# A change to a kernel

A Trainium2 kernel in raw Bass. Each change is traced through the code before it is run; then its result is given, and at the end why.

## The inputs

From the reference program:

~~~python
kernel_name = 'mk_xattn_ffn_d4_seqx_r4_b75f92'
~~~

The reference program's inputs, by name, type and shape:

~~~text
x: float32 [4, 512, 256]
ctx_1024: float32 [4, 1601, 256]
L0_xattn_wq_w: float32 [256, 256]
L0_xattn_wk_w: float32 [256, 256]
L0_xattn_wv_w: float32 [256, 256]
L0_xattn_dense_w: float32 [256, 256]
L0_xattn_wq_b: float32 [256]
L0_xattn_wk_b: float32 [256]
L0_xattn_wv_b: float32 [256]
L0_xattn_dense_b: float32 [256]
L0_ffn_Wg: float32 [256, 8]
L0_ffn_We: float32 [8, 256, 256]
L0_ffn_be: float32 [8, 256]
L1_xattn_Wq: float32 [256, 256]
L1_xattn_bq: float32 [256]
L1_xattn_Wk: float32 [256, 256]
L1_xattn_bk: float32 [256]
L1_xattn_Wv: float32 [256, 256]
L1_xattn_bv: float32 [256]
L1_xattn_Wo: float32 [256, 256]
L1_xattn_bo: float32 [256]
L1_ffn_W_router: float32 [256, 4]
L1_ffn_W1: float32 [4, 256, 1024]
L1_ffn_b1: float32 [4, 1024]
L1_ffn_Wo: float32 [1024, 256]
L1_ffn_bo: float32 [256]
L1_ffn_ln_gamma: float32 [256]
L1_ffn_ln_beta: float32 [256]
L2_xattn_Wq: float32 [256, 256]
L2_xattn_Wk: float32 [256, 256]
L2_xattn_Wv: float32 [256, 256]
L2_xattn_Wo: float32 [256, 256]
L2_ffn_w_shared_in: float32 [256, 512]
L2_ffn_w_shared_out: float32 [256, 256]
L2_ffn_w1_shared: float32 [256, 512]
L2_ffn_w2: float32 [8, 256, 256]
L2_ffn_w_gate: float32 [256, 8]
L2_ffn_gate_bias: float32 [8]
L3_xattn_Wq: float32 [256, 256]
L3_xattn_bq: float32 [256]
L3_xattn_Wk: float32 [256, 256]
L3_xattn_bk: float32 [256]
L3_xattn_Wv: float32 [256, 256]
L3_xattn_bv: float32 [256]
L3_xattn_Wo: float32 [256, 256]
L3_xattn_bo: float32 [256]
L3_ffn_W1: float32 [256, 128]
L3_ffn_b1: float32 [128]
L3_ffn_W2: float32 [128, 16]
L3_ffn_b2: float32 [16]
L3_ffn_Wg1: float32 [256, 128]
L3_ffn_bg1: float32 [128]
L3_ffn_Wg2: float32 [128, 1]
L3_ffn_bg2: float32 [1]
L3_ffn_expert_scales: float32 [16, 256]
L3_ffn_expert_biases: float32 [16, 256]
~~~

## The kernel

This version passes the check below. Parts that the changes do not touch are left out, as marked.

~~~python
from collections import Counter
from contextlib import ExitStack
import numpy as np
import concourse.bass as bass
from concourse import mybir
F32 = mybir.dt.float32
F32R = mybir.dt.float32r
BF16 = mybir.dt.bfloat16
I32 = mybir.dt.int32
U32 = mybir.dt.uint32
ALU = mybir.AluOpType
ACT = mybir.ActivationFunctionType
AX = mybir.AxisListType
P = 128
BATCH, SEQ, DM = 4, 512, 256
# ... lines 16 to 19 left out
KC = DM // P
# ... lines 21 to 23 left out
GROUPS = HEADS // GROUP
UNITS = BATCH * GROUPS
KEY_CHUNKS = [(k, min(P, CTX - k)) for k in range(0, CTX, P)]
KEY_BLOCKS = [(k, min(BANK, CTX - k)) for k in range(0, CTX, BANK)]
# ... lines 28 to 46 left out
FC = SEQ // P
# ... lines 48 to 60 left out
        self.sem, self.n = sem, 0
# ... lines 62 to 83 left out
    def sem(self, name):
        if name not in self.sems:
            self.sems[name] = self.top.enter_context(self.nc.semaphore(name))
        return self.sems[name]
    def sbuf(self, scope, name, shape, dt=F32):
        self.names += 1
        return scope.enter_context(self.nc.sbuf_tensor(f"{name}_{self.names}", shape, dt))
# ... lines 91 to 102 left out
    def at(self, step, j=0):
        return self.visit[step + (("bank", j),)]
    def filled(self, k):
        return self.sem(f"filled{k}")
# ... lines 107 to 114 left out
def spread(steps, begin, end):
    return [(begin + (i + 0.5) * (end - begin) / len(steps), step) for i, step in enumerate(steps)]
def in_order(placed):
    return [step for _, _, step in sorted((place, n, step) for n, (place, step) in enumerate(placed)) if step[0] != "idle"]
# ... lines 119 to 124 left out
def mm(e, dst, pairs, tile_position=None):
    for i, (lhsT, rhs) in enumerate(pairs):
        if tile_position is None:
            last = e.matmul(dst, lhsT, rhs, start=i == 0, stop=i == len(pairs) - 1)
        else:
            last = e.matmul(dst, lhsT, rhs, start=i == 0, stop=i == len(pairs) - 1, tile_position=tile_position)
    return last
def mm3(e, dst, items):
# ... lines 133 to 135 left out
    return mm(e, dst, passes)
# ... lines 137 to 142 left out
def x_final(c, f, b):
    if f < 0:
        return c.sem(f"x_in{b}"), 16
    if f == 3:
        return c.sem("f1_added"), c.nth["f1_add", f, b]
    if f == 7:
        return c.sem("f3_added"), c.nth["f3_row", f, 4 * b + 3]
    last = {0: ("proj", f, b, 3), 1: ("f0_biases", f, 4 * b + 3), 2: ("l1_proj", f, b, 2), 4: ("proj", f, b, 3),
            5: ("f2_routed", f, 4 * b + 3, E2 // 2 - 1), 6: ("proj", f, b, 3)}[f]
    k, v = c.at(last)
    return c.drained(k), v
# ... lines 154 to 166 left out
class Norm:
    def __init__(self, c):
        self.c = c
    def steps(self, f, b):
        return [("n_stats", f, b, i) for i in range(4)] + [
            ("n_power", f, b), ("n_root", f, b), ("n_rows", f, b, 0), ("n_rows", f, b, 2), ("idle",),
            ("n_turn", f, b, 0), ("n_turn", f, b, 2)]
# ... lines 174 to 205 left out
    def vector(self, e, step):
# ... lines 207 to 211 left out
        if kind == "n_stats":
            i = step[3]
            if i == 0:
                e.wait_ge(*x_final(c, f - 1, b))
# ... lines 216 to 251 left out
class Attention:
    def __init__(self, c, norm, f, tag, softmax, biased, after=None):
        self.c, self.norm, self.f, self.tag, self.softmax, self.biased, self.after = c, norm, f, tag, softmax, biased, after
# ... lines 255 to 267 left out
    def work(self, sc, mine):
# ... lines 269 to 284 left out
        if self.after:
            self.after.share(self)
# ... lines 287 to 291 left out
    def value_steps(self, b, begin, end):
        return [("values", self.f, b, i) for i in range(begin, end)]
    def cycle_steps(self, u, i):
# ... lines 295 to 299 left out
        steps = []
# ... lines 301 to 311 left out
        if self.softmax and u + 1 < UNITS:
# ... lines 313 to 317 left out
    def cycle_maxima(self, u, i):
# ... lines 319 to 321 left out
        return self.max_steps(ahead)[first:first + (5 if i < 6 else 2)] if ahead < UNITS else []
    def slot_steps(self, u, i):
        f, (b, g) = self.f, divmod(u, GROUPS)
        keys = [self.key_steps(b + 1, cc) for cc in range(KC)]
        steps = [("turn_acc", f, u - 1)] if self.softmax and u and i == 2 else []
# ... lines 327 to 331 left out
        elif g == 1:
            if i < 2 and b:
                steps += [("proj", f, b - 1, t) for t in (2 * i, 2 * i + 1)]
            if i >= 3 and b + 1 < BATCH:
                steps += [self.query_steps(b + 1)[0:1], self.query_steps(b + 1)[1:2], keys[0][0:1], keys[0][1:2]][i - 3]
        elif g == 2 and i < 4 and b + 1 < BATCH:
            steps += [keys[0][2:4], keys[1][0:1], keys[1][1:2], keys[1][2:4]][i]
        elif g == 3 and i > 1 and b + 1 < BATCH:
            steps += self.value_steps(b + 1, *((0, 1), (1, 3), (3, 4), (4, 6), (6, 7))[i - 2])
        others = {(0, 5): ("ctx", f, b + 1), (2, 1): ("half", f, 4 * b + 4, 0), (2, 4): ("half", f, 4 * b + 4, 1)}
        if (g, i) in others and b + 1 < BATCH:
            steps.append(others[g, i])
        return steps
    def behind_maxima(self, step):
        return self.softmax and step[2:4] >= (UNITS - 2, 10)
    def max_steps(self, u):
        return [("max", self.f, u, p, qt, i) for p in range(HALVES) for qt in range(SEQ // P) for i in range(MAX_SPLIT)]
    def plan(self, mine):
        c, f, softmax = self.c, self.f, self.softmax
        self.acc = 3 if softmax else 6
        if softmax:
            scores = misc = turns = first_values = Ring(0, 1, 2)
            maxima, prelude, tail = Ring(4, 6), Ring(4, 5, 6, 7), Ring(0, 1, 2, 4, 5, 6, 7)
        else:
            scores, misc, turns, first_values = Ring(0, 2, 4), Ring(7), Ring(0, 1, 2), Ring(7, 3)
            maxima, prelude = None, Ring(3, 4, 5, 7)
        ring, placed = {}, []
        def put(steps, begin, end, banks=None):
            ring.update(dict.fromkeys(steps, banks))
            placed.extend(spread(steps, begin, end))
        if 0 in mine:
            put(self.norm.steps(f, 0)[:8], -3.7, -3.6)
            put(self.norm.steps(f, 0)[9:], -2.45, -2.4, turns)
        for b in mine:
            if b:
                put(self.norm.steps(f, b), GROUPS * (b - 1) + 0.05, GROUPS * (b - 1) + 0.9, misc)
        put(self.key_steps(0, 0), -3.5, -2.5, prelude)
        put(self.query_steps(0)[:1], -2.35, -2.3, prelude)
        put([("half", f, 0, 0)], -2.28, -2.28)
        put(self.query_steps(0)[1:], -2.25, -2.2, prelude)
        put(self.key_steps(0, 1), -2, -1.6, prelude)
        put([("half", f, 0, 1)], -1.25, -1.25)
        for i, step in enumerate(self.value_steps(0, 0, 7)):
            at = -1.5 + 0.5 * (i // 3) + 0.01 * (i % 3)
            put([step], at, at, first_values)
        put([("warm", f)], -0.29, -0.29)
        if softmax:
            put([("ones", f, 1)], -1.5, -1.5)
            put([("ones", f, 2)], -1.1, -1.1)
            put(self.max_steps(0) + [("max_close", f, 0)], -1.2, -0.2, maxima)
            put(self.max_steps(1)[:2], -0.2, -0.15, maxima)
            put([("max_turn", f, 0)], -0.14, -0.14, misc)
            put(self.max_steps(1)[2:7], -0.13, 0, maxima)
        put([("unit", f, 1)], -1.1, -1.1)
        if self.biased:
            put([("fold", f)], -0.22, -0.22, misc)
        for u in range(UNITS):
            steps = [step for i in range(7) for step in self.cycle_steps(u, i)]
            put(steps, u, u + 1, misc)
# ... lines 391 to 394 left out
            if u + 2 < UNITS and (u + 2) % GROUPS:
                put([("unit", f, u + 2)], u + 0.02, u + 0.02)
        for b in range(BATCH):
            first = b * GROUPS
            if self.biased:
# ... lines 400 to 408 stand in the diff
        if softmax:
            put([("turn_acc", f, UNITS - 1)] + [("turn_ctx", f, BATCH - 1, t0) for t0 in (0, 2)], UNITS + 0.1, UNITS + 0.2, misc)
        put([("proj", f, BATCH - 1, t) for t in range(4)], UNITS + 0.3, UNITS + 0.4, misc)
        self.order = in_order(placed)
        one_bank = ("keys", "query", "values", "proj", "fold", "turn_acc", "turn_ctx", "max", "max_turn", "n_turn", "scores")
        one_bank += self.after.BANKED if self.after else ()
        self.exp_n, self.split_n, self.beside, seconds, last_max, n = {}, {}, {}, set(), {}, 0
        for step in self.order:
# ... lines 417 to 429 left out
            if kind in ("keys", "query"):
                kind = "early" if self.early(step) else "late"
                c.count[kind] += 1
                self.split_n[step] = c.count[kind]
    def load(self, e, first):
# ... lines 435 to 443 left out
        if first:
            for b in range(1, BATCH):
# ... lines 446 to 461 left out
    def load_context(self, e, b):
        c = self.c
        src = c.I["ctxT"][:, b, :].rearrange("(k p) s -> p k s", p=P)
        for n, (k0, kn) in enumerate(KEY_BLOCKS):
            e.dma_start(self.ctxT[:, :, k0:k0 + kn], src[:, :, k0:k0 + kn]).then_inc(c.sem(f"ctx_in{n}"), 16)
# ... lines 467 to 470 left out
    def unit_in(self, u, p):
        b, g = divmod(u, GROUPS)
        if g == 0:
            return self.c.sem(f"half_in{p}"), 16 * LOADS * (BATCH * self.past + b + 1)
        of_slot = [v for v in range(UNITS) if v % GROUPS and v % 3 == u % 3]
# ... lines 476 to 484 left out
    def tensor(self, e):
        c, f, softmax, norm = self.c, self.f, self.softmax, self.norm
        rows = STACK if softmax else PART_ROWS
        for step in self.order:
# ... lines 489 to 494 left out
            if kind == "keys":
                _, _, b, cc, n = step
                k0, kn = KEY_BLOCKS[n]
                if b == cc == n == 0:
                    self.wait_key_weights(e)
                if cc == 0:
                    e.wait_ge(c.sem(f"ctx_in{n}"), 16 * (BATCH * self.past + b + 1))
                mm(e, bank[:, 0:kn], [(self.wk[:, q, cc * P:(cc + 1) * P], self.ctxT[:, q, k0:k0 + kn])
                                      for q in range(KC)]).then_inc(c.filled(k), 1)
            elif kind == "query":
# ... lines 505 to 509 left out
                mm(e, bank, [(self.wq[:, q, cc * P:(cc + 1) * P], c.hT[:, q, rows_of(b)])
                             for q in range(KC)]).then_inc(c.filled(k), 1)
            elif kind == "values":
# ... lines 513 to 515 left out
                for n in range(len(KEY_BLOCKS) if i == 0 else 0):
                    e.wait_ge(c.sem(f"ctx_in{n}"), 16 * (BATCH * self.past + b + 1))
                k0, kn = KEY_CHUNKS[i]
                mm(e, bank[0:kn, 0:DM], [(self.ctxT[:, q, k0:k0 + kn], self.wv[:, q, :])
                                         for q in range(KC)]).then_inc(c.filled(k), 1)
            elif kind == "max":
# ... lines 522 to 528 left out
                for j in range(2):
                    at = slice(64 * j, 64 * j + PART_ROWS)
                    t = mm(e, c.bank(k + j)[:, 0:MAX_WIDTH], [(self.qst[u % 3][at, p, qt * P:(qt + 1) * P],
# ... lines 532 to 538 left out
            elif kind == "scores":
                _, _, u, kc, h0 = step
                k0, kn = KEY_CHUNKS[kc]
# ... lines 542 to 551 left out
                for h in range(h0, h0 + self.wide):
                    at = slice(64 * (h % 2), 64 * (h % 2) + rows)
                    t = mm(e, c.bank(k + h - h0)[0:kn, :], [(self.kst[u % 3][at, h // 2, k0:k0 + kn],
# ... lines 555 to 574 left out
            elif kind == "fold":
                e.wait_ge(c.sem("bv_spread"), c.nth[step])
                mm(e, bank[:, 0:DM], [(self.accs[:, q * P:(q + 1) * P], self.wo[:, q, :]) for q in range(KC)]).then_inc(c.filled(k), 1)
# ... lines 578 to 583 left out
            elif kind == "turn_ctx":
                _, _, b, t0 = step
                k0, v0 = c.at(("turn_acc", f, 4 * b + 3))
                e.wait_ge(c.drained(k0), v0)
                for j in range(2):
                    for q in range(KC):
                        at = (KC * j + q) * P
                        t = e.transpose(bank[:, at:at + P], self.crow[:, t0 + j, q * P:(q + 1) * P], c.ident[:, :])
                t.then_inc(c.filled(k), 1)
            elif kind == "proj":
                _, _, b, t = step
                if softmax:
                    k0, v0 = c.at(("turn_ctx", f, b, t - t % 2))
                    e.wait_ge(c.drained(k0), v0)
                elif t == 0:
                    e.wait_ge(c.sem("evacuated"), c.nth["evacuate", f, 4 * b + 3])
                left = self.cT if softmax else self.ctxn[b % 2]
                mm(e, bank[:, 0:DM], [(left[:, g, t * P:(t + 1) * P], self.wo[:, g, :])
                                      for g in range(left.shape[1])]).then_inc(c.filled(k), 1)
            elif self.after and self.after.owns(step):
                self.after.tensor_step(e, step)
            else:
                norm.tensor(e, step)
    def scalar(self, e):
        c, f, softmax, norm = self.c, self.f, self.softmax, self.norm
        for step in self.order:
            kind = step[0]
            if kind in ("keys", "query"):
                (k, v), (raw, hi, bias) = c.at(step), self.split_of(step)
                if not (softmax or self.early(step)):
# ... lines 614 to 622 left out
                if self.early(step):
# ... lines 624 to 659 left out
            elif kind == "turn_ctx":
                _, _, b, t0 = step
                k, v = c.at(step)
                if b and t0 == 0:
                    k0, v0 = c.at(("proj", f, b - 1, 3))
                    e.wait_ge(c.filled(k0), v0)
                e.wait_ge(c.filled(k), v)
                src = c.bank(k).rearrange("p (t q n) -> p q t n", q=KC, n=P)
                e.activation(self.cT[:, :, t0 * P:(t0 + 2) * P].rearrange("p q (t n) -> p q t n", n=P), src,
# ... lines 669 to 681 left out
        _, _, b, i = step
# ... lines 683 to 686 left out
        _, _, b, i = step
# ... lines 688 to 691 left out
    def split_of(self, step):
        if step[0] == "keys":
            _, _, b, cc, n = step
            k0, kn = KEY_BLOCKS[n]
# ... lines 696 to 700 left out
    def early(self, step):
# ... lines 702 to 709 left out
    def vector(self, e):
        c, f, softmax, norm = self.c, self.f, self.softmax, self.norm
        e.memset(c.bank(self.acc), 0.0).then_inc(c.sem("acc_zeroed"), 1)
        for step in self.order:
# ... lines 714 to 770 left out
            elif kind == "turn_acc":
# ... lines 772 to 774 left out
                if b and g == 0:
                    k0, v0 = c.at(("turn_ctx", f, b - 1, 2))
                    e.wait_ge(c.filled(k0), v0)
# ... lines 778 to 787 left out
            elif kind == "proj":
# ... lines 789 to 793 left out
                else:
                    e.wait_ge(*x_final(c, f - 1, b))
# ... lines 796 to 802 left out
        c, f, softmax, norm = self.c, self.f, self.softmax, self.norm
# ... lines 804 to 841 left out
    def wait_place(self, e, u):
        if u >= 3:
            e.wait_ge(*self.last_scores(u - 3))
        elif self.softmax:
            e.wait_ge(self.c.sem(f"ones{u}"), (0, 6).index(self.f) + 1)
# ... lines 847 to 887 left out
class Gates:
# ... lines 889 to 913 left out
    def vector(self, e, step):
# ... lines 915 to 942 left out
        elif kind == "g_hot":
            e.wait_ge(*self.last[g])
            e.wait_ge(c.sem(f"iota_made{self.f}"), 1)
            for i, o in enumerate(self.hot):
# ... lines 947 to 952 left out
    def weigh(self, e, g, weight):
        c, ts = self.c, tiles_of(g)
        e.wait_ge(*self.last[g])
        for i, o in enumerate(self.hot):
# ... lines 957 to 960 left out
    def logits(self, e, step, norm, w):
        c, _, g = self.c, *step[1:]
# ... lines 963 to 967 left out
        for i in range(4):
            t = 4 * g + i
            last = mm(e, c.bank(k)[:, i * n:(i + 1) * n], [(c.hT[:, q, t * P:(t + 1) * P], w[:, q, :]) for q in range(KC)])
# ... lines 971 to 981 left out
        self.c, self.f, self.norm = c, f, norm
# ... lines 983 to 998 left out
class FeedForward0:
    def __init__(self, c, norm, f):
        self.c, self.norm, self.f = c, norm, f
# ... lines 1002 to 1014 left out
    def work(self, sc, mine):
# ... lines 1016 to 1020 left out
        ring, placed = Ring(*range(8)), [(-0.14, ("f0_we", f))]
        for g in range(BATCH):
            ready = self.norm.steps(f, g) if g in mine else []
            ready += [("logits", f, g), ("h_split", f, g)] + self.gates.softmax_steps(g) + self.gates.largest_steps(g)
            ready += [("f0_shares", f, g), ("f0_weigh", f, g), ("idle",), ("f0_turn", f, g)]
# ... lines 1026 to 1028 left out
            placed += spread(ready, g - 0.9, g - 0.15) + spread(main, g, g + 1)
            if g + 1 < BATCH:
                placed += spread(self.norm.steps(f + 1, g)[:6], g + 1.1, g + 1.9)
        self.order = in_order(placed)
        for step in self.order:
            c.number(step, ring if step[0] in ("logits", "f0_turn", "f0_experts", "f0_biases", "n_turn") else None)
    def tensor(self, e):
        c, f, gates = self.c, self.f, self.gates
        for step in self.order:
# ... lines 1038 to 1057 left out
            elif kind == "f0_biases":
                t = step[2]
                k, v = c.at(step)
                if t % 4 == 0:
                    k0, v0 = c.at(("f0_turn", f, t // 4))
                    e.wait_ge(c.drained(k0), v0)
                if v > 1:
                    e.wait_ge(c.drained(k), v - 1)
                mm(e, c.bank(k)[:, 0:DM], [(self.dT[:, t * P:(t + 1) * P], self.be[:, :])]).then_inc(c.filled(k), 1)
# ... lines 1067 to 1071 left out
    def scalar(self, e):
        c, f = self.c, self.f
        for step in self.order:
# ... lines 1075 to 1097 left out
    def vector(self, e):
        c, f, gates, norm = self.c, self.f, self.gates, self.norm
        for step in self.order:
# ... lines 1101 to 1150 left out
    def gpsimd(self, e):
        self.gates.make_iota(e)
        for step in self.order:
# ... lines 1154 to 1161 left out
class Autocorrelation:
# ... lines 1163 to 1165 left out
        self.c, self.norm, self.f = c, norm, f
    def place(self, sc):
# ... lines 1168 to 1171 left out
        self.fwd, self.inv = c.sbuf(sc, "fwd", [P, FC, SEQ]), c.sbuf(sc, "inv", [P, FC, SEQ])
# ... lines 1173 to 1176 left out
    def load(self, e, first):
# ... lines 1178 to 1181 left out
        load_weight(e, self.inv, I["idft"], w_in)
# ... lines 1183 to 1186 left out
    def wait_weights(self, e):
        e.wait_ge(self.c.sem("l1_weights_in"), 160)
    def work(self, sc, mine):
        c, f, half = self.c, self.f, self.HALF
        self.ctx = [c.sbuf(sc, "ctx", [P, KC, SEQ]) for _ in range(BATCH)]
# ... lines 1192 to 1200 stand in the diff
            return [c.sbuf(sc, name, shape, dt) for _ in range(2)]
        self.corr, self.kern = both("corr", [half, SEQ]), both("kern", [half, SEQ])
        self.top8, self.idx, self.idxf = both("top8", [half, 8]), both("idx", [half, 8], U32), both("idxf", [half, 8])
        self.neg, self.tot, self.wts = both("neg", [half, 1]), both("tot", [half, 1]), both("wts", [half, 8])
        self.kernT = both("kernT", [P, FC, half])
# ... lines 1206 to 1228 stand in the diff
        for step in self.order:
            c.number(step, ring if step[0] in banked else None)
    def spectrum_steps(self, name, b):
        return [("l1_spec", self.f, name, b, f0) for f0 in (0, 2)]
    def columns(self, n):
# ... lines 1234 to 1240 left out
    def tensor(self, e):
        c, f, half = self.c, self.f, self.HALF
        for step in self.order:
            kind = step[0]
            if kind in ("l1_crow", "l1_dft", "l1_spec", "l1_corr", "l1_kturn", "l1_kspec", "l1_time", "l1_proj"):
# ... lines 1246 to 1249 left out
            if kind == "l1_crow":
                _, _, b, t0 = step
                e.wait_ge(c.sem(f"l1_ctx_in{b}"), 16)
                for j in range(2):
                    for q in range(KC):
                        at = (KC * j + q) * P
                        t = e.transpose(bank[:, at:at + P], self.ctx[b][:, q, (t0 + j) * P:(t0 + j + 1) * P], c.ident[:, :])
                t.then_inc(c.filled(k), 1)
            elif kind == "l1_dft":
# ... lines 1259 to 1261 left out
                if src == "h":
                    e.wait_ge(c.sem("l1_rows_made"), c.nth["l1_rows", f, b])
                else:
                    for t0 in (0, 2):
                        e.wait_ge(*self.made(("l1_crow", f, b, t0)))
                rows = (self.hrows if src == "h" else self.crows)[b % 2]
                mm(e, bank, [(rows[:, q, i * P:(i + 1) * P], self.fwd[:, q, :]) for q in range(FC)]).then_inc(c.filled(k), 1)
            elif kind == "l1_spec":
# ... lines 1270 to 1273 left out
                for j in range(2):
                    at = (f0 + j) * P
                    t = mm(e, bank[:, j * DM:(j + 1) * DM], [(src[:, q, at:at + P], self.w[name][:, q, :]) for q in range(KC)])
                t.then_inc(c.filled(k), 1)
            elif kind == "l1_corr":
# ... lines 1279 to 1281 left out
                mm(e, bank[0:half, :], [(re[:, 0, at], self.inv[:, 0, :]), (re[:, 1, at], self.inv[:, 1, :]),
                                        (im[:, 0, at], self.inv[:, 2, :]), (im[:, 1, at], self.inv[:, 3, :])]).then_inc(c.filled(k), 1)
            elif kind == "l1_kturn":
                n = step[2]
                e.wait_ge(c.sem("l1_kern"), n + 1)
                for q in range(FC):
                    t = e.transpose(bank[:, q * half:(q + 1) * half], self.kern[n][:, q * P:(q + 1) * P], c.ident[0:half, 0:half])
                t.then_inc(c.filled(k), 1)
            elif kind == "l1_kspec":
                n = step[2]
                e.wait_ge(*self.made(("l1_kturn", f, n)))
                for j in range(FC):
                    t = mm(e, bank[:, j * half:(j + 1) * half], [(self.fwd[:, q, j * P:(j + 1) * P], self.kernT[n][:, q, :])
                                                                 for q in range(FC)])
                t.then_inc(c.filled(k), 1)
# ... lines 1297 to 1303 stand in the diff
                for i in range(KC):
                    e.wait_ge(*self.made(("l1_time", f, b, i)))
                for j in range(2):
                    q0 = (t0 + j) * P
                    t = mm(e, bank[:, j * DM:(j + 1) * DM], [(self.turned[b % 2][:, q, q0:q0 + P], self.w["o"][:, q, :])
                                                             for q in range(KC)])
# ... lines 1310 to 1312 left out
    def spectrum(self, name, b):
        return self.vf[b] if name == "v" else self.freq["qk".index(name)]
    def scalar(self, e):
        c, f = self.c, self.f
        for step in self.order:
            kind = step[0]
            if kind == "l1_crow":
                _, _, b, t0 = step
# ... lines 1321 to 1324 left out
                e.activation(self.crows[b % 2][:, t0:t0 + 2, :].rearrange("p t d -> p (t d)"), c.bank(k),
# ... lines 1326 to 1347 left out
            elif kind == "l1_kturn":
# ... lines 1349 to 1351 left out
                e.activation(self.kernT[n][:, :, :].rearrange("p t n -> p (t n)"), c.bank(k)[:, 0:FC * self.HALF],
                             ACT.Copy).then_inc(c.drained(k), 1)
            elif kind == "l1_time":
                _, _, b, i = step
                k, v = c.at(step)
                e.wait_ge(*self.seen(("l1_proj", f, b - 2, 2) if b >= 2 else ("l1_spec", f, "q", b + 2, 2)))
# ... lines 1358 to 1361 left out
    def vector(self, e):
        c, f = self.c, self.f
        for step in self.order:
            kind = step[0]
            if kind == "l1_rows":
# ... lines 1367 to 1386 left out
            elif kind == "l1_prod":
# ... lines 1388 to 1408 left out
            elif kind == "l1_kspec":
                at = self.columns(step[2])
                k, v = c.at(step)
                view = c.bank(k)[:, 0:FC * self.HALF].rearrange("p (f n) -> p f n", n=self.HALF)
# ... lines 1413 to 1420 left out
            elif kind == "l1_out":
                self.delay(e, step)
            elif kind == "l1_proj":
                _, _, b, t0 = step
                k, v = c.at(step)
                rows = c.x[:, 4 * b + t0:4 * b + t0 + 2, :].rearrange("p t d -> p (t d)")
                e.wait_ge(c.sem("l1_biased"), c.nth["l1_bias", f, b])
# ... lines 1428 to 1431 left out
    def correlate(self, e, b):
# ... lines 1433 to 1437 left out
        for i, (qo, ko) in enumerate(self.PRODUCTS):
            p = self.prod[i % 2]
            if i >= 2:
                e.wait_ge(c.dve.sem, read[i - 2])
            elif b:
                e.wait_ge(c.sem("l1_crossed"), b)
            t = e.tensor_tensor(p[:, :, :], self.freq[0][:, qo:qo + 2, :], self.freq[1][:, ko:ko + 2, :], ALU.mult)
# ... lines 1445 to 1454 left out
            else:
                t.then_inc(c.sem("l1_crossed"), 1)
    def cross_spectrum(self, e, n):
        c, at = self.c, self.columns(n)
        re, qiki, im, qikr = (t[:, :, at] for t in self.cross)
        re0, qiki0, im0, hold = self.cross[0][0:1, 0, at], self.cross[1][0:1, 0, at], self.cross[2][0:1, 0, at], self.hold[:, at]
        e.wait_ge(c.sem("l1_crossed"), 2 * n + 2)
# ... lines 1462 to 1487 left out
        self.last = c.dve.count(e.tensor_scalar(wts[:, 0:TOP], wts[:, 0:TOP], tot[:, 0:1], None, ALU.mult))
    def delay(self, e, step):
        c, (_, f, b, i) = self.c, step
        e.wait_ge(c.sem("l1_delays"), b // 2 + 1)
        for f0 in (0, 2):
# ... lines 1493 to 1503 stand in the diff
                per_head = by[:, i, b * HEADS:(b + 1) * HEADS].unsqueeze(2).to_broadcast([P, HEADS, DH])
                a = c.dve.count(e.tensor_tensor(p[:, n, :].rearrange("p (h d) -> p h d", d=DH),
                                                vf[:, v, :].rearrange("p (h d) -> p h d", d=DH), per_head, ALU.mult))
            e.wait_ge(c.dve.sem, a)
            s = e.tensor_tensor(o[:, row, :], p1[:, n, :], p2[:, n, :], op)
        s.then_inc(c.sem("l1_out_made"), 1)
    def gpsimd(self, e):
# ... lines 1511 to 1514 left out
        for step in self.order:
            if step[0] == "l1_bias":
# ... lines 1517 to 1519 left out
                e.wait_ge(c.sem("l1_rows_made"), c.nth["l1_rows", f, b])
# ... lines 1521 to 1524 left out
    def sync(self, e):
        c = self.c
        for b in range(BATCH):
            e.dma_start(self.ctx[b][:, :, :],
                        c.I["ctxT"][:, b, 0:SEQ].rearrange("(k p) s -> p k s", p=P)).then_inc(c.sem(f"l1_ctx_in{b}"), 16)
class FeedForward1:
    PIECES = 1 + IC
    def __init__(self, c, norm, f):
        self.c, self.norm, self.f = c, norm, f
# ... lines 1534 to 1562 left out
    def work(self, sc, mine):
# ... lines 1564 to 1577 left out
        placed = [((-0.45, -0.4, 0.01)[n] if n < 3 else 0.09 * (n - 2), ("f1_piece", f, n)) for n in range(self.PIECES)]
        for g in range(BATCH):
            ready = self.norm.steps(f, g) if g in mine else []
            ready += [("logits", f, g)] + self.gates.largest_steps(g) + [("idle",), ("f1_turn", f, g), ("f1_half", f, g)]
            placed += spread(ready, g - 0.95, g - 0.35)
            placed += spread([("f1_expert", f, g, ex) for ex in range(E1)], g - 0.25, g - 0.2)
            placed += spread([("f1_first", f, g, i) for i in range(IC)], g, g + 0.75)
            placed += spread([("f1_second", f, g, i) for i in range(4)], g + 0.8, g + 1)
            placed.append((g + 0.4, ("f1_residual", f, g)))
            placed += spread([("f1_power", f, g), ("f1_root", f, g), ("f1_scale", f, g), ("idle",), ("f1_add", f, g)],
                             g + 1.05, g + 1.25)
            if g + 1 < BATCH:
                placed += spread(self.norm.steps(f + 1, g), g + 1.3, g + 1.7)
        self.order = in_order(placed)
        ring = Ring(*range(8))
        banked = ("logits", "f1_turn", "f1_expert", "f1_first", "f1_second", "n_turn")
        for step in self.order:
# ... lines 1595 to 1601 left out
    def tensor(self, e):
        c, f, gates = self.c, self.f, self.gates
        for step in self.order:
# ... lines 1605 to 1616 left out
            elif kind == "f1_expert":
# ... lines 1618 to 1620 left out
                mm(e, bank, [(self.pickb[:, ex, :], self.hotb[g % 2][:, :])]).then_inc(c.filled(k), 1)
            elif kind == "f1_first":
# ... lines 1623 to 1628 left out
                for ex in range(E1):
                    if i == 0:
                        for j, pair in enumerate(passes):
# ... lines 1632 to 1637 left out
                for j, pair in enumerate(passes):
                    t = e.matmul(bank, *pair, start=i > 0 and j == 0, stop=j == len(passes) - 1)
                t.then_inc(c.filled(k), 1)
            elif kind == "f1_second":
# ... lines 1642 to 1644 left out
                mm(e, bank[:, 0:DM], [(self.inner[:, j, i * P:(i + 1) * P], self.wo[:, j, :])
# ... lines 1646 to 1648 left out
    def scalar(self, e):
        c, f = self.c, self.f
        for step in self.order:
# ... lines 1652 to 1682 left out
    def vector(self, e):
        c, f, gates, norm = self.c, self.f, self.gates, self.norm
        low = c.dve.count(e.memset(gates.v[:, :, :], -3.4e38))
        for step in self.order:
# ... lines 1687 to 1725 left out
            elif kind == "f1_residual":
# ... lines 1727 to 1729 left out
                e.wait_ge(*x_final(c, f - 1, g))
# ... lines 1731 to 1821 left out
class FeedForward2:
    def __init__(self, c, norm, f):
        self.c, self.norm, self.f = c, norm, f
# ... lines 1825 to 1842 left out
    def work(self, sc, mine):
# ... lines 1844 to 1850 left out
        self.parts = [(name, k, slice(None)) for name in ("wsi", "w1", "wso") for k in range(KC)]
        self.parts += [("w2", k, slice(at, at + 2)) for k in range(KC) for at in range(0, E2, 2)]
        ring, placed = Ring(*range(8)), [(-0.14, ("f2_split", f))]
        for g in range(BATCH):
# ... lines 1855 to 1860 left out
            placed += spread(ready, g - 0.9, g - 0.15) + spread(main, g, g + 1)
            if g + 1 < BATCH:
                placed += spread(self.norm.steps(f + 1, g), g + 1.1, g + 1.9)
        self.order = in_order(placed)
        banked = ("logits", "f2_hidden", "f2_shared", "f2_routed", "n_turn")
        for step in self.order:
# ... lines 1867 to 1876 left out
    def tensor(self, e):
        c, f, gates = self.c, self.f, self.gates
        for step in self.order:
# ... lines 1880 to 1914 left out
    def scalar(self, e):
        c, f = self.c, self.f
        for step in self.order:
            kind = step[0]
            if kind == "f2_split":
                e.wait_ge(c.sem("f2_hidden_in"), 32)
                for name, q, part in self.parts:
# ... lines 1922 to 1926 left out
            elif kind == "f2_hidden":
# ... lines 1928 to 1934 left out
                if g >= 2:
                    k0, v0 = c.at(("f2_routed", f, 4 * (g - 2) + 3, E2 // 2 - 1))
                    e.wait_ge(c.filled(k0), v0)
# ... lines 1938 to 1942 left out
    def split_lo(self, e, k, sem):
        for n, (name, q, part) in enumerate(self.parts):
# ... lines 1945 to 1949 left out
    def vector(self, e):
        c, f, gates, norm = self.c, self.f, self.gates, self.norm
        for step in self.order:
# ... lines 1953 to 1972 left out
            elif kind == "f2_shared":
                t = step[2]
                k, v = c.at(step)
                if t % 4 == 0:
                    e.wait_ge(*x_final(c, f - 1, t // 4))
# ... lines 1978 to 2000 left out
    def gpsimd(self, e):
        c, f = self.c, self.f
        self.gates.make_iota(e)
        for step in self.order:
# ... lines 2005 to 2019 left out
class FeedForward3:
# ... lines 2021 to 2023 left out
        self.c, self.norm, self.f, self.rows_normed = c, norm, f, {}
    def place(self, sc):
# ... lines 2026 to 2033 left out
        self.places = c.sbuf(sc, "places", [P, self.STACKED])
# ... lines 2035 to 2045 left out
        for at in (0, self.LOW):
# ... lines 2047 to 2050 left out
    def prepare(self, e):
        c, low = self.c, self.LOW
        self.gates.make_iota(e)
        a = c.pool.count(e.memset(self.places[:, :], -1.0))
        e.wait_ge(c.sem(f"iota_made{self.f}"), 1)
        e.wait_ge(c.pool.sem, a)
        e.tensor_copy(self.places[:, 0:E3], self.gates.iota[:, :])
        e.tensor_copy(self.places[:, low:low + E3], self.gates.iota[:, :]).then_inc(c.sem("f3_places"), 1)
# ... lines 2059 to 2067 left out
    def batch_steps(self, g):
        f = self.f
        ready = [("f3_hidden", f, g, 0), ("f3_hidden", f, g, 1), ("f3_scores", f, g, 0), ("f3_scores", f, g, 1),
                 ("f3_rows", f, g)] + self.gates.softmax_steps(g) + self.gates.largest_steps(g)[:2]
        return ready + [("f3_hot", f, g), ("idle",), ("f3_turn", f, g), ("idle",)] + [("f3_row", f, t) for t in range(4 * g, 4 * g + 4)]
    def share(self, attention):
        place, rows, hot = attention.ctxT[:, :, :].rearrange("p k s -> p (k s)"), 4 * DM, 4 * self.STACKED
        self.left = ("values", attention.f, BATCH - 1, LAST_KC)
        self.loaded = attention.unit_in(UNITS - 1, 0)
        self.early = [place[:, i * SEQ:(i + 1) * SEQ] for i in range(2)] + [
            attention.qp.hi[0:self.STACKED, 0, :], place[:, 2 * SEQ:2 * SEQ + rows].rearrange("p (t d) -> p t d", d=DM),
            place[:, 2 * SEQ + rows:2 * SEQ + rows + hot].rearrange("p (t e) -> p t e", t=4)]
    def work(self, sc, mine):
        c, f = self.c, self.f
# ... lines 2082 to 2099 stand in the diff
    def tensor_step(self, e, step):
        c, f, gates, kind = self.c, self.f, self.gates, step[0]
        if kind in ("f3_hidden", "f3_scores", "f3_row"):
            k, v = c.at(step)
            if v > 1:
                e.wait_ge(c.drained(k), v - 1)
        if kind == "f3_hidden":
# ... lines 2107 to 2112 left out
            mm(e, c.bank(k), [(w[:, q, :], c.hT[:, q, rows_of(g)]) for q in range(KC)]).then_inc(c.filled(k), 1)
        elif kind == "f3_scores":
            _, _, g, j = step
            k0, v0 = c.at(("f3_hidden", f, g, j))
            e.wait_ge(c.drained(k0), v0)
            src, w, n = self.buffers(g)[j], (self.w2, self.wg2)[j], (E3, 1)[j]
            for i in range(4):
                t = mm(e, c.bank(k)[:, i * n:(i + 1) * n], [(src[:, i * P:(i + 1) * P], w[:, 0, :])])
            t.then_inc(c.filled(k), 1)
        elif kind == "f3_turn":
# ... lines 2123 to 2129 left out
        elif kind == "f3_row":
            t = step[2]
            k0, v0 = c.at(("f3_turn", f, t // 4))
            e.wait_ge(c.drained(k0), v0)
            if t == 0:
                e.wait_ge(c.sem("f3_split"), 1)
            mm(e, c.bank(k), [(self.buffers(t // 4)[2][:, t % 4 * P:(t % 4 + 1) * P], self.scale_bias[:, :])]).then_inc(c.filled(k), 1)
    def tensor(self, e):
        for step in self.order:
            self.tensor_step(e, step) if self.owns(step) else self.norm.tensor(e, step)
    def scalar_step(self, e, step):
        c, f, kind = self.c, self.f, step[0]
        if kind == "f3_hidden":
            _, _, g, j = step
            k, v = c.at(step)
            if g == j == 0:
# ... lines 2146 to 2152 stand in the diff
        elif kind == "f3_scores" and step[3] == 1:
            k, v = c.at(step)
            e.wait_ge(c.filled(k), v)
            e.activation(self.gate[:, tiles_of(step[2])], c.bank(k)[:, 0:4], ACT.Exp, scale=-1.0,
                         bias=self.minus_bg2[:, 0:1]).then_inc(c.drained(k), 1)
        elif kind == "f3_turn":
            g = step[2]
# ... lines 2160 to 2168 stand in the diff
            self.gates.scalar(e, step)
    def scalar(self, e):
        for step in self.order:
            self.scalar_step(e, step) if self.owns(step) else self.norm.scalar(e, step)
    def vector_step(self, e, step):
        c, f, gates, kind = self.c, self.f, self.gates, step[0]
        if kind == "f3_scores":
# ... lines 2176 to 2185 left out
            else:
                k0, v0 = c.at(("f3_scores", f, g, 0))
                e.wait_ge(c.drained(k), v)
                a = c.dve.count(e.tensor_scalar(gate, gate, 1.0, None, ALU.add))
                e.wait_ge(c.dve.sem, a)
                a = c.dve.count(e.reciprocal(gate, gate))
                e.wait_ge(c.drained(k0), v0)
                e.wait_ge(c.dve.sem, a)
                a = c.dve.count(e.tensor_tensor(rows, rows, over(gate, E3), ALU.mult))
# ... lines 2195 to 2205 stand in the diff
                a = c.dve.count(e.tensor_scalar(self.buffers(g)[3][:, i, :], c.x[:, t, :], c.meanvar[:, t, 0:1],
                                                c.rstd[:, t:t + 1], ALU.subtract, ALU.mult))
            self.rows_normed[g] = a
        elif kind == "f3_hot":
# ... lines 2210 to 2218 stand in the diff
            t = step[2]
            k, v = c.at(step)
            h = self.buffers(t // 4)[3][:, t % 4, :]
            e.wait_ge(c.dve.sem, self.rows_normed[t // 4])
            e.wait_ge(c.filled(k), v)
# ... lines 2224 to 2227 left out
    def vector(self, e):
        for step in self.order:
            self.vector_step(e, step) if self.owns(step) else self.norm.vector(e, step)
    def gpsimd_step(self, e, step):
        if step[0] == "f3_row":
# ... lines 2233 to 2236 left out
    def gpsimd(self, e):
        for step in self.order:
# ... lines 2239 to 2241 left out
class Phases:
    ENGINES = ("tensor", "vector", "scalar", "gpsimd")
    def __init__(self, c):
        self.c, norm = c, Norm(c)
# ... lines 2246 to 2248 left out
        self.all.append(self.all[6].after)
    def place(self):
        for chain in CHAINS:
            scopes = {f: ExitStack() for f in chain}
            for f in chain[::-1]:
                self.all[f].place(scopes[f])
            for f in chain:
                with ExitStack() as working:
                    self.all[f].work(working, range(BATCH) if f == 0 else [BATCH - 1])
# ... lines 2258 to 2267 left out
    def vector(self, e):
        for f, phase in enumerate(self.all):
# ... lines 2270 to 2272 left out
    def scalar(self, e):
        for f, phase in enumerate(self.all):
# ... lines 2275 to 2277 left out
    def gpsimd(self, e):
# ... lines 2279 to 2284 left out
        for chain in CHAINS:
            self.wait_left(e, chain[0])
            for f in chain:
                if f in (0, 2, 4, 6):
                    self.all[f].zero(e)
            for f in chain:
# ... lines 2291 to 2293 left out
    def sync(self, e):
        c = self.c
        for chain in CHAINS:
            self.wait_left(e, chain[0])
            for n, f in enumerate(chain):
                if n:
                    self.wait_loaded(e, chain[n - 1])
                self.all[f].load(e, f == 0)
            for f in chain:
# ... lines 2303 to 2305 left out
        for b in range(BATCH):
            e.wait_ge(*x_final(c, LAST_PHASE, b))
            e.dma_start(c.out[b].rearrange("(t p) d -> p t d", p=P), c.x[:, 4 * b:4 * b + 4, :]).then_inc(c.sem(f"store{b}"), 16)
        for b in range(BATCH):
# ... lines 2310 to 2332 left out
def dft_tables():
# ... lines 2334 to 2341 left out
    inv = np.concatenate([(np.cos(angle) * weight).T, (-np.sin(angle) * weight).T], 0)
    inv[half] = nyquist / n
    return fwd.astype(np.float32), inv.astype(np.float32)
# ... lines 2345 to 2355 left out
def kernel(**inputs):
# ... lines 2357 to 2370 left out
    out = nc.dram_tensor("out_dram", (BATCH, SEQ, DM), F32, kind="ExternalOutput").ap()
# ... lines 2372 to 2374 left out
~~~

## The check

Each version is built for the chip and then run in the instruction-level simulator with its race detector on. The run must end, and the outputs must be finite and agree with the reference within bounds. A version can fail by a data race, a semaphore race, a deadlock, NaN or inf, wrong values, a read of memory that it has not written, or a refusal by the build. The simulator fills memory that was never written with NaN and refuses most reads of bytes that still belong to an earlier tile. The race detector takes semaphore waits and drains, with what follows from them, as order. Queue order serves between TensorE's matmuls and transposes, except in the row-tile case below; on another engine it does not order a compute instruction's write after an earlier compute instruction's read, whatever the distance. It also counts as data races, when nothing orders them, two engines on one PSUM bank and 32-partition quadrant, reads included; two matmuls from different row tiles of one tiling mode into one bank and quadrant; and two Pool instructions in which different Q7 cores both read or both write the same 16 partitions, the cores being counted from each operand's start partition. A wait on an engine's compute instruction covers its earlier compute instructions. Most reads of SBUF or PSUM bytes last written under another tensor's name are refused, padding included.

## Change 1, to the kernel above

~~~diff
--- before.py
+++ after.py
@@ -400,9 +400,8 @@
                 put([("bias", f, b)], first + 0.6, first + 0.6)
             if b + 1 < BATCH and self.after:
                 put(self.norm.steps(f + 1, b), first + GROUPS + 1.9, first + GROUPS + 3.2, misc)
-                if b < 2:
-                    begin, end = ((-1.28, -0.65), (-0.6, 0.25))[b]
-                    put(self.after.batch_steps(b), UNITS + begin, UNITS + end, misc)
+                if b == 0:
+                    put(self.after.batch_steps(0), UNITS - 0.98, UNITS - 0.1, misc)
             elif b + 1 < BATCH:
                 put(self.norm.steps(f + 1, b), first + GROUPS + 1.9, min(first + GROUPS + 3.2, UNITS - 0.02), misc)
         put([("pv", f, UNITS - 1, LAST_KC), ("evacuate", f, UNITS - 1)], UNITS, UNITS)
@@ -1192,9 +1191,9 @@
         self.iota_i, self.iota = c.sbuf(sc, "iota_i", [P, SEQ], I32), c.sbuf(sc, "iota", [P, SEQ])
         self.hrows, self.crows = ([c.sbuf(sc, name, [P, FC, DM]) for _ in range(2)] for name in ("hrows", "crows"))
         self.turned = [c.sbuf(sc, "turned", [P, KC, SEQ]) for _ in range(2)]
-        self.freq = [c.sbuf(sc, "freq", [P, FC, DM]) for _ in range(2)]
+        self.freq, self.delayed = ([c.sbuf(sc, name, [P, FC, DM]) for _ in range(2)] for name in ("freq", "delayed"))
         self.vf = [c.sbuf(sc, "vf", [P, FC, DM]) for _ in range(BATCH)]
-        self.prod = [c.sbuf(sc, "prod", [P, 2, DM]) for _ in range(2)]
+        self.prod, self.parts = ([c.sbuf(sc, name, [P, 2, DM]) for _ in range(2)] for name in ("prod", "parts"))
         self.cross = [c.sbuf(sc, "cross", [P, 2, NB]) for _ in range(4)]
         self.hold = c.sbuf(sc, "hold", [1, NB])
         def both(name, shape, dt=F32):
@@ -1206,23 +1205,28 @@
         self.cr, self.ci, self.cr2 = (c.sbuf(sc, name, [P, 2, NB]) for name in ("cr", "ci", "cr2"))
         placed = []
         for b in mine:
-            placed += spread(self.norm.steps(f, b)[:6], b - 1, b - 0.1)
+            placed += spread(self.norm.steps(f, b)[:6], 0.02, 0.9)
         for b in range(BATCH):
-            placed += spread([("l1_crow", f, b, 0), ("l1_rows", f, b), ("l1_crow", f, b, 2)], b - 0.3, b + 0.05)
+            at = max(b - 0.6, -0.1)
+            placed += [(at, ("l1_rows", f, b))]
+            placed += spread([("l1_crow", f, b, t0) for t0 in (0, 2)], b - 0.12 if b else 0.3, b - 0.05 if b else 0.34)
             placed += spread([("l1_dft", f, src, b, i) for src in "hc" for i in range(KC)] + self.spectrum_steps("q", b)
-                             + self.spectrum_steps("k", b) + [("l1_prod", f, b)], b + 0.05, b + 1)
-        placed += [(BATCH + 0.5 * b - 0.1, ("l1_bias", f, b)) for b in range(BATCH)]
-        for n in range(2):
+                             + self.spectrum_steps("k", b) + [("l1_prod", f, b)], b, b + 0.98)
+            placed += [(BATCH + 0.1 * b, ("l1_bias", f, b))]
+        for n, at in enumerate((2, 4)):
             chain = [("l1_cross", f, n), ("l1_corr", f, n)] + [("l1_term", f, n, i) for i in range(TOP)]
-            at = 2 * n + 2
-            placed += spread(chain + [("idle",), ("l1_kturn", f, n), ("idle",), ("l1_kspec", f, n)], at, at + 1.7 - 0.1 * n)
-        for b, at in enumerate((3.3, 3.7, 4.02, 4.9)):
-            placed += spread(self.spectrum_steps("v", b), at, at + 0.2)
-        for b, at in enumerate((4.3, 5.1, 5.9, 6.5)):
-            placed += spread([("l1_out", f, b, i) for i in range(2)], at - 0.3, at - 0.02)
-            placed += spread([("l1_time", f, b, i) for i in range(KC)] + [("l1_proj", f, b, t0) for t0 in (0, 2)], at, at + 0.5)
-            if b + 1 < BATCH:
-                placed += spread(self.norm.steps(f + 1, b), at + 0.6, at + 1.3)
+            places = (2.02, 2.1, 2.2, 2.3, 2.4, 2.5, 2.6, 2.7) if n == 0 else (4.0, 4.12, 4.2, 4.21, 4.22, 4.23, 4.24, 4.25)
+            placed += zip(places, chain)
+            placed += [(2.8, ("l1_kturn", f, n)), (2.95, ("l1_kspec", f, n))] if n == 0 else [
+                (4.5, ("l1_kturn", f, n)), (4.6, ("l1_kspec", f, n))]
+        for b, at in enumerate((2.97, 3.27, 4.02, 4.75)):
+            placed += spread(self.spectrum_steps("v", b), at, at + 0.02)
+        for b, at in enumerate((3.3, 3.5, 4.77, 4.9)):
+            placed += spread([("l1_out", f, b, i) for i in range(2)], at, at + 0.1)
+        for b, places in enumerate(((4.3, 4.32, 4.4, 4.42), (4.55, 4.65, 4.7, 4.72), (5.1, 5.12, 5.3, 5.32), (5.2, 5.22, 5.4, 5.42))):
+            placed += zip(places, [("l1_time", f, b, i) for i in range(KC)] + [("l1_proj", f, b, t0) for t0 in (0, 2)])
+        for b, at in enumerate((5.0, 5.15, 5.42)):
+            placed += spread(self.norm.steps(f + 1, b), at, at + 0.3)
         self.order = in_order(placed)
         ring = Ring(*range(8))
         banked = ("l1_crow", "l1_dft", "l1_spec", "l1_corr", "l1_kturn", "l1_kspec", "l1_time", "l1_proj", "n_turn")
@@ -1297,7 +1301,7 @@
             elif kind == "l1_time":
                 _, _, b, i = step
                 e.wait_ge(c.sem("l1_out_made"), c.nth["l1_out", f, b, 1])
-                mm(e, bank, [(self.freq[b % 2][:, q, i * P:(i + 1) * P], self.inv[:, q, :])
+                mm(e, bank, [(self.delayed[b % 2][:, q, i * P:(i + 1) * P], self.inv[:, q, :])
                              for q in range(FC)]).then_inc(c.filled(k), 1)
             elif kind == "l1_proj":
                 _, _, b, t0 = step
@@ -1493,11 +1497,9 @@
             e.wait_ge(*self.made(("l1_spec", f, "v", b, f0)))
         if c.nth[step] > 1:
             e.wait_ge(c.sem("l1_out_made"), c.nth[step] - 1)
-        else:
-            e.wait_ge(c.sem("l1_crossed"), BATCH)
         if b >= 2:
             e.wait_ge(*self.seen(("l1_time", f, b - 2, KC - 1)))
-        o, vf, (p1, p2) = self.freq[b % 2], self.vf[b], self.prod
+        o, vf, (p1, p2) = self.delayed[b % 2], self.vf[b], self.parts
         for n, (v1, c1, v2, c2, row, op) in enumerate(((i, self.cr, 2 + i, self.ci, i, ALU.add),
                                                        (2 + i, self.cr2, i, self.ci, 2 + i, ALU.subtract))):
             for p, v, by in ((p1, v1, c1), (p2, v2, c2)):
@@ -2082,18 +2084,18 @@
         self.late = [[c.sbuf(sc, "relu", [P, SEQ])[:, :], c.sbuf(sc, "tanh", [P, SEQ])[:, :],
                       c.sbuf(sc, "hotT", [self.STACKED, SEQ], F32R)[:, :], c.sbuf(sc, "h", [P, 4, DM])[:, :, :],
                       c.sbuf(sc, "hot", [P, 4, self.STACKED])[:, :, :]]
-                     for _ in range(2)]
-        self.order = in_order(spread(self.norm.steps(f, 3), 0, 0.3) + spread(self.batch_steps(2), 0.02, 0.5)
-                              + spread(self.batch_steps(3), 0.32, 1))
+                     for _ in range(3)]
+        self.order = in_order(spread(self.batch_steps(1), -0.4, 0.15) + spread(self.norm.steps(f, 3), 0, 0.35)
+                              + spread(self.batch_steps(2), -0.1, 0.45) + spread(self.batch_steps(3), 0.37, 1))
         ring = Ring(*range(8))
         for step in self.order:
             c.number(step, ring if step[0] in self.BANKED + ("n_turn",) else None)
     BANKED = ("f3_hidden", "f3_scores", "f3_turn", "f3_row")
     def buffers(self, g):
-        return self.late[g - 2] if g >= 2 else self.early
-    def wait_place(self, e, g, before):
-        if g < 2:
-            k, v = self.c.at(self.left if g == 0 else before)
+        return self.late[g - 1] if g else self.early
+    def wait_place(self, e, g):
+        if g == 0:
+            k, v = self.c.at(self.left)
             e.wait_ge(self.c.filled(k), v)
     def owns(self, step):
         return step[0][:3] == "f3_" or step[0][:2] == "g_"
@@ -2146,7 +2148,7 @@
                 self.wait_weights(e)
                 a = c.act.count(e.activation(self.minus_bg2[:, :], self.bg2[:, :], ACT.Copy, scale=-1.0))
                 e.wait_ge(c.act.sem, a)
-            self.wait_place(e, g, ("f3_scores", f, g - 1, j))
+            self.wait_place(e, g)
             e.wait_ge(c.filled(k), v)
             e.activation(self.buffers(g)[j], c.bank(k), (ACT.Relu, ACT.Tanh)[j],
                          bias=(self.b1, self.bg1)[j][:, 0:1]).then_inc(c.drained(k), 1)
@@ -2160,9 +2162,6 @@
             k, v = c.at(step)
             if g == 0:
                 e.wait_ge(*self.loaded)
-            elif g == 1:
-                k0, v0 = c.at(("f3_row", f, 3))
-                e.wait_ge(c.filled(k0), v0)
             e.wait_ge(c.filled(k), v)
             e.activation(self.buffers(g)[2], c.bank(k)[0:self.STACKED, :], ACT.Copy).then_inc(c.drained(k), 1)
         else:
@@ -2195,11 +2194,7 @@
                 gates.last[g] = c.dve.sem, a
         elif kind == "f3_rows":
             g = step[2]
-            if g == 0:
-                k, v = c.at(self.left)
-                e.wait_ge(c.filled(k), v)
-            elif g == 1:
-                e.wait_ge(*x_final(c, f, 0))
+            self.wait_place(e, g)
             e.wait_ge(*x_final(c, f - 1, g))
             for i in range(4):
                 t = 4 * g + i
@@ -2210,9 +2205,6 @@
             g = step[2]
             e.wait_ge(*gates.last[g])
             e.wait_ge(c.sem("f3_places"), 1)
-            if g == 1:
-                k, v = c.at(("f3_turn", f, 0))
-                e.wait_ge(c.filled(k), v)
             e.tensor_tensor(self.buffers(g)[4], self.places[:, :].unsqueeze(1).to_broadcast([P, 4, self.STACKED]),
                             over(gates.idxf[:, tiles_of(g), 0], self.STACKED), ALU.is_equal).then_inc(c.sem("f3_hot"), 1)
         elif kind == "f3_row":
~~~

### Trace

1. Hunks in order.
   - Attention.plan: `batch_steps(0)` of the follower moves to UNITS-0.98..UNITS-0.1, and `batch_steps(1)` leaves this phase.
   - Autocorrelation.work, buffers: new pairs `delayed` ([P, FC, DM]) and `parts` ([P, 2, DM]).
   - Autocorrelation.work, schedule: every place is rewritten (norm, `l1_rows`, `l1_crow`, `l1_dft`, `l1_spec`, `l1_prod`, `l1_bias`, chains, `l1_out`, `l1_time`, `l1_proj`).
   - tensor `l1_time`: the stationary operand becomes `delayed[b % 2]`.
   - `delay`: output `delayed`, scratch `parts`; the wait on `l1_crossed` >= BATCH goes.
   - FeedForward3: `late` has three sets, `buffers(g)` is `late[g-1]` for g >= 1, batch 1 is scheduled here, and the g == 1 waits go from scalar and vector.

2. Space. `delayed` adds 2 x 4 x 256 x 4 = 8192 bytes per partition and `parts` adds 2 x 2 x 256 x 4 = 4096 bytes. The third `late` set adds 2048 + 2048 + 2048 + 4096 bytes plus `hot`. The other tensors of these scopes are partly left out, so no total can be formed.

3. Attention hunk. Batch 0 still uses `early`, which overlays ctxT. Its first writers, `f3_hidden` and `f3_rows`, both call `wait_place`, which for g == 0 waits on `c.filled(k)` of `self.left`, the last "values" matmul. The hotT overlay on `qp.hi` still has `e.wait_ge(*self.loaded)`. Both g == 0 waits survive the rewrite.

4. FeedForward3, removed waits. For g == 1 these guarded reuse of `early` after batch 0: relu and tanh behind `f3_scores`, hotT behind `f3_row` 3, h behind `x_final(c, f, 0)`, hot behind `f3_turn` 0. Batch 1 now maps to `late[0]`, batch 2 to `late[1]` and batch 3 to `late[2]`, each allocated separately and written by one batch only. No reuse is left for those waits to guard. `x_final(f - 1, g)` remains for the read of `c.x`.

5. `delay` and its scratch. Does losing `l1_crossed` >= 4 expose `freq` or `prod`? `delayed` and `parts` are now separate from the operands of `correlate`, so neither tensor is touched here. Between two `l1_out` steps, `e.wait_ge(c.sem("l1_out_made"), c.nth[step] - 1)` covers the earlier reads of `parts`; inside a step the two values of n use different slices. For b >= 2, `self.seen(("l1_time", f, b - 2, KC - 1))` guards `delayed[b % 2]`. `l1_time` reads `delayed` after `l1_out_made` reaches the second half's count. All legal fp32 SBUF operands, all written before that read.

6. Late part of the schedule, run by hand. `l1_kspec` 0 is at 2.95 and `l1_out` 0 at 3.325 and 3.375; v spectra 0 are near 2.98, ahead of it. `l1_out` 2 is at 4.795 and 4.845, after `l1_kspec` 1 at 4.6 and `l1_time` 0 at 4.3 and 4.32. `l1_out` 3 is at 4.925 and 4.975, after `l1_time` 1 at 4.55 and 4.65. `l1_time` 2 at 5.1 has its scalar wait on `l1_proj` 0 at 4.42; `l1_time` 3 at 5.2 on `l1_proj` 1 at 4.72. These waits all point backwards in the order.

7. Norm, rows and bias. `mine` for this phase is [3]. Its statistics run at 0.02..0.9 and `l1_rows` 3 at 2.4, so statistics come first. `l1_bias` b at 4 + 0.1b comes after every `l1_rows` and keeps its `l1_rows_made` wait.

8. Early part, b = 0. KC = 256 // 128 = 2. The list handed to `spread` holds h0, h1, c0, c1 of `l1_dft`, two q spectra, two k spectra and `l1_prod`: nine steps over 0..0.98. Places are (i + 0.5) x 0.98 / 9:
   - h0 at 0.054, h1 at 0.163
   - c0 at 0.272, c1 at 0.381
   - q at 0.490 and 0.599.

   `l1_crow` for b = 0 takes the else arms, `0.3` and `0.34`: its two steps are at 0.3 + 0.5 x 0.02 = 0.31 and 0.33.

9. Does c0 then precede the transposes it depends on? `in_order` sorts by place, so the sequence is h0, h1, c0 (0.272), crow t0=0 (0.31), crow t0=2 (0.33), c1 (0.381). The tensor engine walks this list with `for step in self.order`. At c0 it executes `for t0 in (0, 2): e.wait_ge(*self.made(("l1_crow", f, b, t0)))`. That crow is made by the chain: tensor `e.transpose(...)` with `t.then_inc(c.filled(k), 1)`, then the scalar `e.activation(self.crows[b % 2]...` out of that bank. The transposes stand behind c0 on the very queue that waits. `made` itself is not printed, but the same helper guards `l1_kturn`, `l1_time` and v spectra as "evacuated result"; the `l1_crow` evacuation is the scalar activation.

10. Could something release it? Reordering on the PE pulls only LDWEIGHTS ahead of matmuls, with MATMULs in program order, as the Trainium skill's tensor engine page states; a transpose cannot pass a blocking semaphore wait ahead of it. The scalar copy needs a transpose that has not been issued, and the awaited value is that step's own visit count on its bank, so an earlier visit's drain would not reach it. Nothing on scalar, vector or gpsimd issues the transpose instead.

11. Other batches. For b = 1, crow is at 0.8975 and 0.9325 (from 0.88..0.95: 0.88 + 0.0175 = 0.8975), before c0 at 1.272. For b = 3, crow is near 2.9, before 3.272. Only b = 0 is inverted. In the old schedule b = 0 had crow at or before 0.05 and the dfts from 0.05 on, so the order was right there.

12. Weighing. Space, the FeedForward3 reuse and the `delay` scratch show no fault in the printed lines. The inversion at b = 0 is certain on every schedule: the tensor queue waits at 0.272 for a transpose it holds at 0.31. Every other engine then stalls behind it. The run is forecast to stop in a deadlock in the autocorrelation phase, before any value can be compared.

Verdict before the run: it deadlocks (chance of passing: 4 in 100).

### Result

The version deadlocked.

~~~text
DeadlockException: Deadlock detected!
simulate(): machine quiescent with 27 timeline(s) still parked — deadlock:
  core 0 I-18841: parked on SemWait { wait: SyncWait { sync_type: semaphore, id: 110, ant_name: Some("filled6"), wait_mode: sem_ge_imm, wait_value: Some(279), wait_reg: None }, receive_overhead_ns: 7 }
  core 0 I-25013: parked on SemWait { wait: SyncWait { sync_type: semaphore, id: 123, ant_name: Some("filled2"), wait_mode: sem_ge_imm, wait_value: Some(328), wait_reg: None }, receive_overhead_ns: 8 }
[cut]
~~~

## Trying a fix

Steps 8 and 9 found this fault. The parked waits on `filled6` for 279 and `filled2` for 328 are likely evacuations of matmuls or transposes never issued; the message is cut before the other timelines. The repair must place both batch-0 `l1_crow` steps before 0.272.

~~~diff
--- before.py
+++ after.py
@@ -1210,5 +1210,5 @@
             at = max(b - 0.6, -0.1)
             placed += [(at, ("l1_rows", f, b))]
-            placed += spread([("l1_crow", f, b, t0) for t0 in (0, 2)], b - 0.12 if b else 0.3, b - 0.05 if b else 0.34)
+            placed += spread([("l1_crow", f, b, t0) for t0 in (0, 2)], b - 0.12 if b else 0.2, b - 0.05 if b else 0.24)
             placed += spread([("l1_dft", f, src, b, i) for src in "hc" for i in range(KC)] + self.spectrum_steps("q", b)
                              + self.spectrum_steps("k", b) + [("l1_prod", f, b)], b, b + 0.98)
~~~

The transposes now stand at 0.21 and 0.23, behind h1 at 0.163 and ahead of c0 at 0.272, so the wait of `l1_dft` points backwards. No buffer or count is added, and `c.number` assigns bank visits from the new order. The other printed waits of this phase point backwards too. What remains is a hidden fault, perhaps in left-out gate scratch where batches 1 and 2 now interleave, or a race the deadlock hid. Chance of passing: 85 in 100.

The patched version passed the check.

The run confirms that placing both `l1_crow` steps ahead of c0 cures the deadlock without adding a wait, and that no hidden fault shows in the simulator; the patched version was not run on a chip. It gives up only the places 0.31 and 0.33. "The repair must place both" is too strong: moving c0 behind the transposes would also break the cycle. The reading of the two parked waits as evacuations stays a guess. No hunk is proven alone.

## Why change 1 failed

One engine executes its list in order, and a wait may not precede its own producer on that list; `for step in self.order` in `tensor` and the sort in `in_order` fix this. Before the change, batch 0's transposes stood at about -0.24 and -0.01, ahead of every `l1_dft`. A chip would fare no better: MATMULs stay in program order and only LDWEIGHTS is pulled ahead, so the same unsatisfiable wait hangs (not run).

The trace in hindsight. The forecast of the trace was right, and steps 8 to 10 decided it. Steps 9 and 10 rested on a guess about `made`, whose body is left out; the phrase "evacuated result" is not in the printed code. The patched version, which alters only the two places and passes, supports that reading. Step 2 could not total the space; the patched version, with the same buffers, settles that the build has room. The buffer questions of steps 3 to 5 are likewise left without a fault in the simulator.

To carry over. When a change re-places steps in sorted per-engine lists, compute the place of each producer and consumer for the first batch too, and check that no wait on an engine stands ahead of the step on that engine which feeds it, directly or through other engines.
